# A change to a kernel

A Trainium2 kernel in Tile. Each change is traced through the code before it is run; then its result is given, and at the end why.

## The kernel

This version passes the check below. Parts that the changes do not touch are left out, as marked.

~~~python
import math
from contextlib import ExitStack
import numpy as np
import concourse.bass as bass
import concourse.tile as tile
from concourse import mybir
from concourse._compat import with_exitstack
F32 = mybir.dt.float32
F16 = mybir.dt.float16
BF16 = mybir.dt.bfloat16
I32 = mybir.dt.int32
AF = mybir.ActivationFunctionType
# ... lines 13 to 15 left out
P = 128
C = 128
V = 3 * C
R_CUT = 1.4415
N_RBF = 20
EPS = 1e-05
MAGIC = 12582912.0
TWO_PI = float(np.nextafter(np.float32(2.0 * math.pi), np.float32(0.0)))
NORM = 0.5 * math.sqrt(2.0 / R_CUT)
FEAT = 32
CHUNK = 512
WIN = 32
TPC = CHUNK // P
CPG = P // WIN
# ... lines 30 to 37 stand in the diff
LAG = 2
def by_component(ap):
    return ap.rearrange("p (k c) -> p k c", k=3)
class Shared:
    pass
@with_exitstack
def gnn_resnorm(
# ... lines 45 to 64 left out
):
    nc = tc.nc
    n_nodes, width = x.shape
    n_edges = src.shape[0]
    NB = -(-n_nodes // P)
    tail = n_nodes - (NB - 1) * P
    NCH = -(-n_edges // CHUNK)
    NGR = -(-NCH // CPG)
    NCP = NGR * CPG
    sh = Shared()
    sh.x, sh.src, sh.dst, sh.edge_attr, sh.edge_weight, sh.out = (
        x, src, dst, edge_attr, edge_weight, out,
    )
    sh.n_nodes, sh.width, sh.n_edges, sh.NB, sh.tail = n_nodes, width, n_edges, NB, tail
    sh.NCH, sh.NGR, sh.NCP = NCH, NGR, NCP
    const = ctx.enter_context(tc.tile_pool(name="const", bufs=1))
    fields = ctx.enter_context(tc.tile_pool(name="fields", bufs=1))
    front_scope = ctx.enter_context(ExitStack())
    front = front_scope.enter_context(tc.tile_pool(name="front", bufs=1))
# ... lines 84 to 97 left out
    dst_r = edge_rows(dst, 1, I32, 0, "dst_r")
    src_r = edge_rows(src, 1, I32, 0, "src_r")
    wgt_r = edge_rows(edge_weight, 1, F32, 1.0, "wgt_r")
    att_r = edge_rows(edge_attr, 3, F32, 0.0, "att_r")
    sh.store = const.tile([P, NB * width * 3 // 2], F32, name="store")
    sh.xt = sh.store[:, : NB * width].rearrange("p (b f) -> p b f", f=width)
# ... lines 104 to 110 left out
    def load(ap, shape, name):
        t = const.tile(shape, F32, name=name)
        nc.sync.dma_start(t, ap)
        return t
    room = sh.store[:, NB * width :]
    sh.w1_sb, sh.w3_sb, sh.b3_sb = room[:C, :C], room[:C, C : C + V], room[0:1, C + V : C + 2 * V]
    nc.sync.dma_start(sh.w1_sb, w1)
    sh.b1_sb = load(b1.rearrange("(p o) -> p o", o=1), [C, 1], "b1_sb")
    nc.sync.dma_start(sh.w3_sb, w3)
    nc.sync.dma_start(sh.b3_sb, b3.rearrange("(o f) -> o f", o=1))
    w2_sb = const.tile([P, V], F32)
    for i in range(GROUP):
        nc.sync.dma_start(w2_sb[i * FEAT : i * FEAT + N_RBF, :], w2)
        nc.sync.dma_start(
            w2_sb[i * FEAT + N_RBF : i * FEAT + N_RBF + 1, :], b2.rearrange("(o f) -> o f", o=1)
        )
    sh.w2_sb = w2_sb
    sh.u_sb = load(u, [C, C], "u_sb")
    sh.v_sb = load(v, [C, C], "v_sb")
    sh.wu1_sb = load(wu1.rearrange("(h p) f -> p h f", p=C), [C, 2, C], "wu1_sb")
    sh.bu1_sb = load(bu1.rearrange("(p o) -> p o", o=1), [C, 1], "bu1_sb")
    sh.wu2_sb = const.tile([C, 2, C], F32, name="wu2_sb")
    sh.bu2_sb = const.tile([P, 2, C], F32, name="bu2_sb")
    for h, first in ((0, 0), (1, 2 * C)):
        nc.sync.dma_start(sh.wu2_sb[:, h, :], wu2[:, first : first + C])
        part_of = bass.AP(
# ... lines 137 to 143 stand in the diff
    def numbers(shape, pattern, base, step, name):
        t = const.tile(shape, F32, name=name)
        nc.gpsimd.iota(
            t, pattern=pattern, base=base, channel_multiplier=step,
            allow_small_or_imprecise_dtypes=True,
        )
        return t
    lane = numbers([P, P], [[1, P]], 0, 0, "lane")
# ... lines 152 to 158 stand in the diff
    nc.vector.tensor_copy(dst_f, dst_r)
    base = front.tile([NCP, 1], F32)
    nc.vector.tensor_copy(base, dst_f[:, 0:1])
    local_r = front.tile([NCP, CHUNK], F32)
# ... lines 163 to 177 stand in the diff
    nc.gpsimd.iota(
        real, pattern=[[1, CHUNK]], base=0, channel_multiplier=CHUNK,
        allow_small_or_imprecise_dtypes=True,
    )
    nc.vector.scalar_tensor_tensor(off, real, float(n_edges), off, op0=ALU.is_lt, op1=ALU.mult)
    misses = front.tile([NCP, 1], F32)
    nc.vector.tensor_reduce(misses, off, AX.X, ALU.max)
    ones = const.tile([P, P], F32)
# ... lines 186 to 191 stand in the diff
    sh.src_f = fields.tile([P, NGR, TPC * CPG], F32, name="src_f")
    sh.node = fields.tile([P, NGR], F32, name="node")
    src_f = front.tile([NCP, CHUNK], F32)
    nc.vector.tensor_copy(src_f, src_r)
    missed_i = fields.tile([1, 1], I32)
    with tc.tile_pool(name="ps_front", bufs=3, space=PSUM) as ps_front:
        missed = ps_front.tile([1, 1], F32, bufs=1)
        nc.tensor.matmul(missed, misses, ones[:NCP, 0:1], start=True, stop=True)
        nc.vector.tensor_copy(missed_i, missed)
        def by_tile(t, col, per, to):
            tp = ps_front.tile([P, TPC, P], F32, name="tp")
            view = t.rearrange("c (i e k) -> c i e k", i=TPC, k=per)
            for i in range(TPC):
                nc.tensor.transpose(tp[:, i, :NCP], view[:, i, :, col], ident[:NCP, :NCP])
            nc.scalar.copy(
                to.rearrange("p g (i j) -> p i g j", i=TPC),
                tp[:, :, :NCP].rearrange("p i (g j) -> p i g j", j=CPG),
            )
        by_tile(src_f, 0, 1, sh.src_f)
        nc.vector.tensor_copy(sh.src_i, sh.src_f)
        by_tile(local_r, 0, 1, sh.local)
# ... lines 213 to 218 stand in the diff
            part_i[:, 1:2], part_i[:, 0:1], CPG - 1, None, op0=ALU.bitwise_and
        )
        nc.vector.tensor_scalar(
            part_i[:, 2:3], part_i[:, 0:1], WIN - 1, None, op0=ALU.bitwise_and
        )
        part_f = front.tile([P, 2], F32)
        nc.vector.tensor_copy(part_f, part_i[:, 1:3])
        group_of = front.tile([P, 1], F32)
        nc.vector.tensor_sub(group_of, part, part_f[:, 0:1])
        quarter = numbers([P, P], [[1, CPG], [0, WIN]], 0, 0, "quarter")
        spread = front.tile([NCP, P], F32)
        nc.vector.tensor_scalar(
            spread, quarter[:NCP, :], part_f[:NCP, 0:1], None, op0=ALU.is_equal
        )
        first_chunk = numbers([P, NGR], [[CPG, NGR]], 0, 0, "first_chunk")
        bases = front.tile([NCP, NGR], F32)
        nc.vector.tensor_scalar(
            bases, first_chunk[:NCP, :], group_of[:NCP, :], base, op0=ALU.is_equal, op1=ALU.mult
        )
        node_p = ps_front.tile([P, NGR], F32, bufs=1)
        nc.tensor.matmul(node_p, spread, bases, start=True, stop=True)
        nc.vector.tensor_scalar(sh.node, node_p, part_f[:, 1:2], None, op0=ALU.add)
    sh.table1 = tc.dram_tile([NB * P, V + 2 * C], F32, name="table1")
    sh.table2 = tc.dram_tile([NB * P, width], F32, name="table2")
# ... lines 243 to 248 left out
def turns(nc, rbf, r, half_n, n):
    ratio = rbf.tile([P, n], F32, name="ratio")
    nc.vector.tensor_scalar(ratio, r, 1.0 / R_CUT, 1.0, op0=ALU.mult, op1=ALU.min)
    turn = rbf.tile([P, n, N_RBF + 1], F32, name="turn")
    nc.vector.tensor_mul(
        turn[:, :, :N_RBF],
        ratio[:, :, None].to_broadcast([P, n, N_RBF]),
        half_n[:, None, :].to_broadcast([P, n, N_RBF]),
    )
    nc.vector.tensor_scalar(turn[:, :, N_RBF], ratio, 0.5, 0.25, op0=ALU.mult, op1=ALU.add)
    whole = rbf.tile([P, n, N_RBF + 1], F32, name="whole")
    nc.vector.tensor_scalar(whole, turn, MAGIC, MAGIC, op0=ALU.add, op1=ALU.subtract)
    nc.vector.tensor_sub(turn, turn, whole)
# ... lines 262 to 264 left out
    nc.scalar.activation(wave, turn, AF.Sin, scale=TWO_PI)
# ... lines 266 to 278 left out
def second_table(tc, sh):
    nc = tc.nc
    NB, width, x1, ident = sh.NB, sh.width, sh.x1, sh.ident
    with tc.tile_pool(name="upd1", bufs=1) as one, tc.tile_pool(
        name="upd2", bufs=2
    ) as two, tc.tile_pool(name="ps_upd", bufs=1, space=PSUM) as ps_upd:
# ... lines 285 to 288 left out
        for b in range(NB):
            tp = ps_upd.tile([P, 4, P], F32, name="tp", bufs=2)
# ... lines 291 to 318 left out
            np_ = ps_upd.tile([P, P], F32, name="tp", bufs=2)
# ... lines 320 to 348 left out
def normalize(tc, sh, pool, b, row, y):
# ... lines 350 to 354 left out
    scale = pool.tile([P, 1], F32, name="scale")
# ... lines 356 to 363 left out
def first_table(tc, sh):
    nc = tc.nc
    NB = sh.NB
    with tc.tile_pool(name="node1", bufs=1) as one, tc.tile_pool(
        name="node2", bufs=2
    ) as two, tc.tile_pool(name="ps_node", bufs=2, space=PSUM) as ps_node:
        s_t = one.tile([C, NB * P], F32)
        h_t = one.tile([C, NB * P], F32)
        for b0 in range(0, NB, 4):
            n = min(4, NB - b0)
            cols = slice(b0 * P, (b0 + n) * P)
            tp = ps_node.tile([P, 4 * P], F32)
            for b in range(n):
                nc.tensor.transpose(tp[:, b * P : (b + 1) * P], sh.xt[:, b0 + b, V:], sh.ident)
            nc.vector.tensor_copy(s_t[:, cols], tp[:, : n * P])
# ... lines 379 to 389 left out
def table_row(nc, sh, pp, b, row):
    nc.scalar.copy(row[:, V:], pp[:, C:])
    nc.vector.tensor_mul(
        row[:, :V].rearrange("p (k c) -> p k c", k=3),
        sh.xt[:, b, :V].rearrange("p (c k) -> p k c", k=3),
        pp[:, None, :C].to_broadcast([P, 3, C]),
    )
    nc.sync.dma_start(sh.table1[b * P : (b + 1) * P, :], row)
def windowed(tc, sh):
    nc = tc.nc
    NB, NGR, NCH, width = sh.NB, sh.NGR, sh.NCH, sh.width
    lane, ident = sh.lane, sh.ident
    last_rows = sh.n_edges - (NCH - 1) * CHUNK
# ... lines 403 to 409 stand in the diff
            return 0
        n = CHUNK if c < NCH - 1 else last_rows
        return max(0, min(P, n - i * P))
    batches = [(g, i) for g in range(NGR) for i in range(TPC) if lanes(g, i, 0)]
    NT = len(batches)
    def tiles(g, i):
        return [j for j in range(CPG) if lanes(g, i, j)]
    def runs(g, i):
        out = []
        for j in tiles(g, i):
            if out and lanes(g, i, out[-1][-1]) == lanes(g, i, j):
                out[-1].append(j)
            else:
                out.append([j])
        return [(slice(js[0], js[-1] + 1), len(js), lanes(g, i, js[0])) for js in out]
    def own(b):
        return [g for g in (2 * b, 2 * b + 1) if g < NGR]
    def last_source(b):
        return min(2 * b + 2, NGR - 1)
    def group_rows(g):
        return max(j + 1 for j in range(CPG) if lanes(g, 0, j)) * WIN
    def last_tile(g, j):
        return max(i for i in range(TPC) if lanes(g, i, j))
# ... lines 433 to 439 stand in the diff
        at = NB * width + b * width // 2
        return sh.store[:, at : at + width // 2].bitcast(BF16)
    with tc.tile_pool(name="msg", bufs=4) as pool, tc.tile_pool(
        name="rbf", bufs=1
    ) as rbf, tc.tile_pool(name="ps_work", bufs=1, space=PSUM) as ps_work, tc.tile_pool(
        name="ps_sum", bufs=1, space=PSUM
    ) as ps_sum, tc.manual_schedule():
        number = pool.tile([P, LOW], F16, name="number", bufs=1)
        nc.gpsimd.iota(
# ... lines 449 to 456 stand in the diff
        ratio = every
        quarter = pool.tile([P, 1], F32, name="quarter", bufs=1)
# ... lines 459 to 466 stand in the diff
            nc.vector.scalar_tensor_tensor(inv, every, R_CUT, inv, op0=ALU.is_lt, op1=ALU.mult)
            nc.vector.tensor_scalar(ratio, every, 1.0 / R_CUT, 1.0, op0=ALU.mult, op1=ALU.min)
            nc.vector.memset(quarter, 0.25 * TWO_PI)
            nc.scalar.activation(fade, ratio, AF.Sin, bias=quarter, scale=-0.5 * TWO_PI)
        def fades():
            nc.vector.tensor_scalar(fade, fade, NORM, NORM, op0=ALU.mult, op1=ALU.add)
# ... lines 473 to 511 stand in the diff
                if b > 0:
                    put(slice(P - WIN, P), 2, 2 * b - 1)
                if 2 * b + 2 < NGR:
                    put(slice(0, WIN), 2, 2 * b + 2)
# ... lines 516 to 525 stand in the diff
                    out=rows_t[:n, j, :],
                    out_offset=None,
                    in_=sh.table1,
                    in_offset=bass.IndirectOffsetOnAxis(
                        ap=sh.src_i[:n, g, i * CPG + j : i * CPG + j + 1], axis=0
# ... lines 531 to 550 stand in the diff
            nc.scalar.activation(args, args, AF.Sin, scale=TWO_PI)
        basis = pool.tile([P, EPG, FEAT], F32, name="basis", bufs=1)
        nc.gpsimd.memset(basis[:, :, N_RBF:], 0.0)
        nc.gpsimd.memset(basis[:, :, N_RBF], 1.0)
# ... lines 555 to 561 stand in the diff
            tp = work()
            for i in range(TPC):
                nc.tensor.transpose(
                    tp[:, i * P : (i + 1) * P],
                    basis[:, i * CPG : (i + 1) * CPG, :].rearrange("p t f -> p (t f)"), ident,
                )
            turned[g] = pool.tile([P, TPC, P], F32, name="basis_t", bufs=2)
            nc.scalar.copy(turned[g].rearrange("p i e -> p (i e)"), tp)
        def make_hot(g):
            hot = pool.tile([P, EPG, WIN], F32, name="hot", bufs=2)
            nc.vector.tensor_tensor(
                hot,
                lane[:, None, :WIN].to_broadcast([P, EPG, WIN]),
                sh.local[:, g, :, None].to_broadcast([P, EPG, WIN]),
# ... lines 576 to 578 left out
        def make_spread(g, half):
            if half == 0:
                spread[g] = pool.tile([P, EPG, 3, WIN], F32, name="spread", bufs=2)
            n = EPG // 2
            at = slice(half * n, (half + 1) * n)
            nc.vector.tensor_mul(
                spread[g][:, at],
                hots[g][:, at, None, :].to_broadcast([P, n, 3, WIN]),
                sh.attr[:, g, at, :, None].to_broadcast([P, n, 3, WIN]),
# ... lines 588 to 598 stand in the diff
            nc.scalar.activation(quarter, quarter, AF.Relu, scale=-1.0, bias=1.0)
        def edge_factors(t):
            g, i = batches[t]
            eb = ps_work.tile([P, CPG, BANK], F32, name="eb")
            for j in tiles(g, i):
                rows = slice(j * FEAT, j * FEAT + N_RBF + 1)
                nc.tensor.matmul(
                    eb[:, j, :V], turned[g][rows, i, :], sh.w2_sb[rows, :],
                    start=True, stop=True,
                )
            ebs[t] = eb
        def messages(t):
            g, i = batches[t]
            eb, rows_t = ebs.pop(t), rows_of.pop(t)
            msg = pool.tile([P, CPG, V + 2 * C], F32, name="msg", bufs=2)
            for js, n, m in runs(g, i):
                nc.vector.tensor_mul(msg[:m, js, V:], rows_t[:m, js, V:], eb[:m, js, C:V])
                nc.vector.tensor_mul(
                    msg[:m, js, :V].rearrange("p t (k c) -> p t k c", k=3),
                    rows_t[:m, js, :V].rearrange("p t (k c) -> p t k c", k=3),
                    eb[:m, js, None, :C].to_broadcast([m, n, 3, C]),
                )
            msgs[t] = msg
        def mark_sources(t):
            g, i = batches[t]
            one = pool.tile([P, CPG, LOW], F16, name="one", bufs=2)
            for js, n, m in runs(g, i):
                e = g * EPG + i * CPG + js.start
                shape = [m, n, LOW // 2, 2]
                nc.vector.tensor_tensor(
                    one[:m, js, :].rearrange("p t (l h) -> p t l h", h=2),
                    number[:m, :].rearrange("p (l h) -> p l h", h=2)[:, None].to_broadcast(shape),
                    low[:m, e : e + n, None, :].to_broadcast(shape),
                    op=ALU.is_equal,
                )
            onehots[t] = one
        def add_messages(t):
            g, i = batches[t]
            if i == 0:
                aggs[g] = ps_sum.tile([P, width], F32, name="agg")
            agg, msg, js = aggs[g], msgs.pop(t), tiles(g, i)
            for j in js:
                m = lanes(g, i, j)
                nc.tensor.matmul(
                    agg[j * WIN : (j + 1) * WIN, :], hots[g][:m, i * CPG + j, :],
                    msg[:m, j, :width], start=(i == 0), stop=False, skip_group_check=True,
                )
            for c in range(3):
                for j in js:
                    m = lanes(g, i, j)
                    nc.tensor.matmul(
                        agg[j * WIN : (j + 1) * WIN, c * C : (c + 1) * C],
                        spread[g][:m, i * CPG + j, c, :], msg[:m, j, width:],
                        start=False, stop=(i == last_tile(g, j) and c == 2),
                        skip_group_check=True,
                    )
# ... lines 655 to 723 stand in the diff
        def take_block(b):
            blk, xb = blks.pop(b), sh.xt[:, b, :]
            x1 = pool.tile([P, width], F32, name="x1", bufs=2)
            nc.vector.tensor_add(
                x1[:, :V].rearrange("p (c k) -> p k c", k=3),
                xb[:, :V].rearrange("p (c k) -> p k c", k=3),
                by_component(blk[:, :V]),
            )
            nc.vector.tensor_add(x1[:, V:], xb[:, V:], blk[:, V:])
# ... lines 733 to 756 stand in the diff
            for i in range(4):
                nc.tensor.transpose(
                    tp[:, i * P : (i + 1) * P], x1s[b][:, i * C : (i + 1) * C], ident
                )
            x_t = pool.tile([P, 4, P], F32, name="x_t", bufs=1)
            nc.scalar.copy(x_t.rearrange("p i n -> p (i n)"), tp)
            upd[b] = [x_t]
        def times_u(b):
            (x_t,) = upd[b]
            vu_p = work()
# ... lines 767 to 771 left out
            nc.scalar.copy(vu[:, 0, :], vu_p[:, :V])
            upd[b].append(vu)
        def u_times(b):
            x_t, vu = upd[b]
            vut_p = work()
# ... lines 777 to 780 left out
            nc.scalar.copy(vu[:, 1, :], vut_p[:, :V])
        def times_v(b):
            x_t, vu = upd[b]
            vv_p = work()
# ... lines 785 to 792 left out
            nc.scalar.copy(vv, vv_p[:, :V])
            upd[b].extend((vv, square))
        def over_parts(out, flat, first):
            parts = flat.rearrange("p (c k) -> p k c", k=3)
            for k in range(3):
                lhs, rhs = (parts[:, k, :], ident) if first else (ident, parts[:, k, :])
                nc.tensor.matmul(out, lhs, rhs, start=(first and k == 0), stop=(k == 2))
        def lengths(b):
            square = upd[b].pop()
            tp = work()
# ... lines 803 to 806 left out
        def hidden(b):
            x_t, vu, vv, n_t = upd[b]
            hp = work()
# ... lines 810 to 819 left out
        def factors(b):
            vu, vv, h_t = upd[b]
            sp = work()
            layer(sp[:, :C], h_t, 0, True)
            s1 = pool.tile([P, C], F32, name="s1", bufs=1)
            nc.scalar.copy(s1, sp[:, :C])
            upd[b].append(s1)
        def scale_row(b):
            vu, vv, h_t, s1 = upd[b]
            row = x1s[b][:, :V]
            nc.vector.tensor_mul(
                row.rearrange("p (c k) -> p c k", k=3),
                vu[:, 0, :].rearrange("p (c k) -> p c k", k=3),
                s1[:, :, None].to_broadcast([P, C, 3]),
# ... lines 834 to 837 left out
        def end_row(b):
            h_t, prod = upd.pop(b)
            sp = work()
            layer(sp[:, :C], h_t, 1, False)
            over_parts(sp[:, :C], prod, False)
            nc.scalar.copy(x1s[b][:, V:], sp[:, :C])
            nc.scalar.copy(table2(b, 0), x1s[b])
        def part_row(b, k):
            if k == 1:
                nc.vector.tensor_sub(x1s[b], x1s[b], table2(b, 0))
                nc.scalar.copy(table2(b, 1), x1s[b])
# ... lines 849 to 855 stand in the diff
                return ps_sum.tile([P, width], F32, name="agg")
            name, banks, k = ("adj", 2, n - 1) if n < 3 else ("eb", CPG, n - 3)
            if k == 0:
                of = ps_sum if name == "adj" else ps_work
                held[name] = of.tile([P, banks, BANK], F32, name=name)
            return held[name][:, k, :]
        def five_rows(name, bufs):
            to = pool.tile([P, CPG, V + 2 * C], F32, name=name, bufs=bufs)
            return to.rearrange("p h f -> p (h f)").rearrange("p (n f) -> p n f", f=width)
        def rows_from(ap, first, n):
# ... lines 866 to 872 stand in the diff
                nc.scalar.dma_start(to[: sh.tail, whole, :], sh.x[(NB - 1) * P :, :])
            for k in range(n):
                kept[first + k] = to[:, k, :]
        def load_rest(first):
            n = min(5, NB - first)
            to = five_rows("msg", 2)
            nc.scalar.dma_start(to[:, :n, :], rows_from(resid, first, n))
            for k in range(n):
                b = first + k
                rows = P if b < NB - 1 else sh.tail
                rest[b] = to[:, k, :]
                nc.gpsimd.tensor_add(rest[b][:rows], rest[b][:rows], kept.pop(b)[:rows])
        def add_out(b, first, end):
            if first == 0:
                accs[b] = accumulator(b)
            acc = accs[b]
# ... lines 889 to 895 stand in the diff
            row = rest.pop(b)
            nc.vector.tensor_add(row, row, accs.pop(b))
            normalize(tc, sh, pool, b, row, row)
        last_step = {}
        for t, (g, _) in enumerate(batches):
            last_step[g] = t
        first, early, late, dve = {}, {}, {}, {}
        def at(when, step, fn, *args):
            when.setdefault(step, []).append((fn, args))
        for g in range(NGR):
            at(early, last_step[g] + 1, close_group, g)
        for t, (g, i) in enumerate(batches):
            if g + 1 < NGR:
                if i == 0 and g > 0:
                    at(dve, t, make_spread, g, 1)
                elif i == 1 and g % 2 == 0:
                    at(dve, t, make_turns, g + 1, min(2, NGR - 1 - g))
                elif i == 2:
                    at(dve, t, make_basis, g + 1)
                    at(dve, t, make_hot, g + 1)
                elif i == 3:
                    at(first, t, turn_basis, g + 1)
                    at(dve, t, make_spread, g + 1, 0)
# ... lines 919 to 930 stand in the diff
            at(dve, begin, make_sel, b)
            at(late, begin + 1, sum_block, b)
# ... lines 933 to 943 stand in the diff
            at(early, begin + 8, factors, b)
            at(dve, begin + 8, scale_row, b)
            at(early, begin + 9, end_row, b)
            ends[b] = begin + 9
        for b in range(NB):
            end = ends[b]
            last = end >= NT
            at(dve, end + (0 if last else 1), part_row, b, 1)
            at(dve, end + (0 if last else 2), part_row, b, 2)
        free = last_step[NGR - 1] + 2
        for first_b in range(0, NB, 5):
            at(dve, free, load_x, first_b)
            at(dve, free + 1 if first_b + 5 < NB else ends[NB - 1] - 5, load_rest, first_b)
        old = NB - 2
        units = [(b, a) for a in range(old) for b in range(ACCS)]
        spare = [(when, step) for step in range(free, ends[NB - 1] + 1) for when in (first, early, late)]
        for n, (b, a) in enumerate(units):
            when, step = spare[n * len(spare) // len(units)]
            at(when, step, add_out, b, a, a + 1)
# ... lines 963 to 974 stand in the diff
        cutoffs()
        for k, (b0, n) in enumerate(spans):
            for b in range(n):
                nc.tensor.transpose(tp[:, k, b * P : (b + 1) * P], sh.xt[:, b0 + b, V:], ident)
            nc.scalar.copy(s_t[:, b0 * P : (b0 + n) * P], tp[:, k, : n * P])
        for k, (b0, n) in enumerate(spans):
# ... lines 981 to 993 stand in the diff
            table_factors(nc, sh, pps[b % len(pps)], h_t, b)
            table_row(nc, sh, pps[b % len(pps)], b, row[:, b % 4, :])
            if beside:
                beside.pop(0)()
        turn_basis(0)
        for i in range(TPC):
# ... lines 1000 to 1004 left out
        for t in range(max(*early, *late, *dve) + 1):
# ... lines 1006 to 1011 left out
            run(first, t)
# ... lines 1013 to 1018 left out
            run(late, t)
            run(dve, t)
        for b in range(ACCS):
            add_out(b, old, NB)
        ended = 0
        for b in range(ACCS, NB):
            upto = {0: 1, 1: 3, 2: 3}[b % ACCS]
# ... lines 1026 to 1035 left out
def _general(ctx, tc, sh):
    nc = tc.nc
    n_edges, width, NB = sh.n_edges, sh.width, sh.NB
    lane, ident = sh.lane, sh.ident
    first_table(tc, sh)
    EP = max(p for p in range(1, P + 1) if n_edges % p == 0)
    EJ = n_edges // EP
    NG = n_edges // (GROUP * P) + NB
    NT = NG * GROUP
    edges = ctx.enter_context(tc.tile_pool(name="edges", bufs=1))
    x1 = sh.x1 = sh.xt
    xt = edges.tile([P, NB, width], F32)
# ... lines 1048 to 1053 left out
    sort_pool = sort_scope.enter_context(tc.tile_pool(name="sort", bufs=1))
    dst_i = sort_pool.tile([EP, EJ], I32)
    nc.sync.dma_start(dst_i, sh.dst.rearrange("(p j) -> p j", p=EP))
    src_e = sort_pool.tile([EP, EJ], I32)
    nc.sync.dma_start(src_e, sh.src.rearrange("(p j) -> p j", p=EP))
    attr_e = sort_pool.tile([EP, EJ, 3], F32)
    nc.sync.dma_start(attr_e, sh.edge_attr.rearrange("(p j) k -> p j k", p=EP))
# ... lines 1061 to 1067 stand in the diff
    nc.gpsimd.iota(
        group_no, pattern=[[1, NG]], base=0, channel_multiplier=0,
        allow_small_or_imprecise_dtypes=True,
    )
    zeros = edges.tile([P, width], F32)
    nc.vector.memset(zeros, 0.0)
    records = tc.dram_tile([P * NT, REC], F32, name="records")
    sums1 = tc.dram_tile([NG * P, width], F32, name="sums1")
    sums2 = tc.dram_tile([NG * P, width], F32, name="sums2")
# ... lines 1077 to 1081 left out
    blk_i = sort_pool.tile([EP, EJ], I32)
    nc.vector.tensor_scalar(blk_i, dst_i, 7, None, op0=ALU.logical_shift_right)
    low_i = sort_pool.tile([EP, EJ], I32)
    nc.vector.tensor_scalar(low_i, dst_i, P - 1, None, op0=ALU.bitwise_and)
    rec_e = sort_pool.tile([EP, EJ, REC], F32)
# ... lines 1087 to 1091 left out
    mine = sort_pool.tile([EP, NB, EJ], F32)
    upto = sort_pool.tile([EP, NB, EJ], F32)
    for b in range(NB):
        nc.vector.tensor_scalar(mine[:, b, :], blk_i, float(b), None, op0=ALU.is_equal)
        nc.vector.tensor_tensor_scan(
            upto[:, b, :], ones[:EP, :EJ], mine[:, b, :], 0.0, op0=ALU.mult, op1=ALU.add
        )
    total = sort_pool.tile([EP, NB], F32)
# ... lines 1100 to 1102 left out
    first = sort_pool.tile([EP, NB], F32)
    with tc.tile_pool(name="ps_sort", bufs=1, space=PSUM) as ps_sort:
        rows_before = ps_sort.tile([EP, NB], F32)
        nc.tensor.matmul(rows_before, before[:EP, :EP], total, start=True, stop=True)
        count = ps_sort.tile([P, NB], F32)
        nc.tensor.matmul(count, ones[:EP, :P], total, start=True, stop=True)
        groups_i = edges.tile([P, NB], I32)
# ... lines 1110 to 1126 left out
    slot = sort_pool.tile([EP, EJ], F32)
# ... lines 1128 to 1135 left out
    nc.vector.scalar_tensor_tensor(row_i, lane_i, float(NT), tile_i, op0=ALU.mult, op1=ALU.add)
# ... lines 1137 to 1147 left out
    keep = edges.tile([P, NG], F32)
# ... lines 1149 to 1156 left out
    nc.vector.tensor_scalar(last_i, last_f, sh.part, None, op0=ALU.add)
# ... lines 1158 to 1169 left out
    with tc.tile_pool(name="rbf", bufs=2) as rbf:
# ... lines 1171 to 1174 left out
    def edge_sums(table, sums, begin, finish, add, pool, ps_agg):
        wide = table.shape[1]
        hots, aggs = {}, {}
# ... lines 1178 to 1185 left out
        for step in range(NT + LAG):
            t = step
            if t < NT:
                rows_t = pool.tile([P, wide], F32, name="rows_t", bufs=8)
# ... lines 1190 to 1199 left out
            if t >= 0:
                g, i = divmod(t, GROUP)
                if i == 0:
                    aggs[g] = ps_agg.tile([P, width], F32, name="agg")
# ... lines 1204 to 1218 left out
    with tc.tile_pool(name="msg", bufs=4) as pool, tc.tile_pool(
        name="ps_agg", bufs=2, space=PSUM
    ) as ps_agg, tc.tile_pool(name="ps_eb", bufs=4, space=PSUM) as ps_eb, tc.tile_pool(
        name="ps_bt", bufs=2, space=PSUM
    ) as ps_bt, tc.manual_schedule():
        basis_t, ebs, msgs = {}, {}, {}
        def turn_basis(g):
            tp = ps_bt.tile([P, P], F32, name="tp")
# ... lines 1227 to 1231 left out
        def edge_factors(t):
# ... lines 1233 to 1235 left out
            ebs[t] = ps_eb.tile([P, V], F32, name="eb")
            rows = slice(i * FEAT, i * FEAT + N_RBF + 1)
# ... lines 1238 to 1240 left out
        def begin1(t, rows_t):
# ... lines 1242 to 1247 left out
            for k in range(3):
                nc.scalar.activation(
                    along[:, k * C : (k + 1) * C], msg[:, V + C :], AF.Copy,
                    scale=slots[:, t, k : k + 1],
# ... lines 1252 to 1274 left out
    with tc.tile_pool(name="fin", bufs=3) as pool, tc.tile_pool(
# ... lines 1276 to 1290 left out
def kernel(**inputs):
# ... lines 1292 to 1294 left out
    arrays, args = {}, []
# ... lines 1296 to 1303 left out
    for i, (shape, dtype) in enumerate(_OUTS):
# ... lines 1305 to 1313 left out
~~~

## The check

Each version is built for the chip and then run in the instruction-level simulator with its race detector on. The run must end, and the outputs must be finite and agree with the reference within bounds. A version can fail by a data race, a semaphore race, a deadlock, NaN or inf, wrong values, a read of memory that it has not written, or a refusal by the build. The simulator fills memory that was never written with NaN and refuses most reads of bytes that still belong to an earlier tile. Tile gives a tile its slot at its first write; tiles of one tag take their slots in the order in which the code first writes them, while other ready work may be reordered; a deadlock over slots is found when the kernel is built.

## Change 1, to the kernel above

~~~diff
--- before.py
+++ after.py
@@ -30,8 +30,9 @@
 GSPAN = 64
 MARGIN = 16
 LOW = 256
-PARTS = 4
-FIFTH = 2.0**-11
+PARTS = 5
+SPAN = GSPAN // CPG + 2 * MARGIN
+REACH = GSPAN - GSPAN // CPG + SPAN
 REC = 8
 GROUP = 4
 LEAD = 3
@@ -137,7 +138,7 @@
             tensor=bu2.tensor, offset=bu2.offset + first, ap=[[0, P], [1, C]]
         )
         nc.sync.dma_start(sh.bu2_sb[:, h, :], part_of)
-    diff = const.tile([P, P], I32)
+    diff = front.tile([P, P], I32)
     nc.gpsimd.iota(diff, pattern=[[1, P]], base=0, channel_multiplier=-1)
     ident = const.tile([P, P], F32)
     nc.vector.tensor_scalar(ident, diff, 0.0, None, op0=ALU.is_equal)
@@ -152,7 +153,7 @@
     part = numbers([P, 1], [[0, 1]], 0, 1, "part")
     half_n = numbers([P, N_RBF], [[1, N_RBF]], 1, 0, "half_n")
     nc.vector.tensor_scalar(half_n, half_n, 0.5, None, op0=ALU.mult)
-    sh.diff, sh.ident, sh.lane, sh.part, sh.half_n = diff, ident, lane, part, half_n
+    sh.ident, sh.lane, sh.part, sh.half_n = ident, lane, part, half_n
     warm = const.tile([P, 1], F32, name="warm")
     nc.scalar.activation(warm, part, AF.Silu)
     dst_f = front.tile([NCP, CHUNK], F32)
@@ -163,15 +164,17 @@
     nc.vector.tensor_scalar(local_r, dst_f, base, None, op0=ALU.subtract)
     per_chunk = GSPAN // CPG
     share = front.tile([NCP, 1], F32)
-    nc.vector.tensor_scalar(share, part[:NCP, :], float(per_chunk), None, op0=ALU.mult)
+    nc.vector.tensor_scalar(
+        share, part[:NCP, :], float(per_chunk), float(-MARGIN), op0=ALU.mult, op1=ALU.add
+    )
     away_r = front.tile([NCP, CHUNK], F32)
     nc.vector.tensor_scalar(away_r, dst_f, share, None, op0=ALU.subtract)
     off = front.tile([NCP, CHUNK], F32)
     nc.vector.tensor_scalar(off, local_r, float(WIN - 1), None, op0=ALU.is_gt)
     for values, bound, op in (
         (local_r, 0.0, ALU.is_lt),
-        (away_r, float(-MARGIN), ALU.is_lt),
-        (away_r, float(per_chunk + MARGIN - 1), ALU.is_gt),
+        (away_r, 0.0, ALU.is_lt),
+        (away_r, float(SPAN - 1), ALU.is_gt),
     ):
         nc.vector.scalar_tensor_tensor(off, values, bound, off, op0=op, op1=ALU.max)
     real = front.tile([NCP, CHUNK], F32)
@@ -186,6 +189,7 @@
     nc.vector.memset(ones, 1.0)
     sh.ones = ones
     sh.local = fields.tile([P, NGR, TPC * CPG], F32, name="local")
+    sh.away = fields.tile([P, NGR, TPC * CPG], F32, name="away")
     sh.weight = fields.tile([P, NGR, TPC * CPG], F32, name="weight")
     sh.attr = fields.tile([P, NGR, TPC * CPG, 3], F32, name="attr")
     sh.src_i = fields.tile([P, NGR, TPC * CPG], I32, name="src_i")
@@ -213,6 +217,7 @@
         by_tile(wgt_r, 0, 1, sh.weight)
         for k in range(3):
             by_tile(att_r, k, 3, sh.attr[:, :, :, k])
+        by_tile(away_r, 0, 1, sh.away)
         part_i = front.tile([P, 3], I32)
         nc.vector.tensor_copy(part_i[:, 0:1], part)
         nc.vector.tensor_scalar(
@@ -403,7 +408,8 @@
     NP = NB * P
     BANK = 512
     EPG = TPC * CPG
-    assert NP <= (PARTS + 1) * LOW and P == 2 * GSPAN and MARGIN <= GSPAN // CPG
+    assert NP == PARTS * LOW and P == 2 * GSPAN and MARGIN <= GSPAN // CPG
+    assert LOW == 2 * P and PARTS * REACH <= BANK
     def lanes(g, i, j):
         c = g * CPG + j
         if c >= NCH:
@@ -433,7 +439,8 @@
     resid = tc.dram_tile([NP, width], F32, name="resid")
     counts_scope = ExitStack()
     keep = counts_scope.enter_context(tc.tile_pool(name="keep", bufs=1))
-    counts = keep.tile([P, NB, NB, P], F16, name="counts")
+    counts = keep.tile([P, NB, NGR * GSPAN + REACH], F16, name="counts")
+    by_group = counts.rearrange("s (p h) n -> s h p n", h=2)
     def table2(b, k):
         if k < 2:
             return sh.xt[:, b, k * width // 2 : (k + 1) * width // 2].bitcast(BF16)
@@ -449,8 +456,7 @@
             number, pattern=[[1, LOW]], base=0, channel_multiplier=0,
             allow_small_or_imprecise_dtypes=True,
         )
-        turn = counts.rearrange("s b a n -> s (b a n)").bitcast(F32)[:, : NGR * N_RBF * EPG]
-        turn = turn.rearrange("p (g n t) -> p g n t", n=N_RBF, t=EPG)
+        turn = pool.tile([P, 2, N_RBF, EPG], F32, name="turn", bufs=1)
         NE = NGR * EPG
         every = sh.weight.rearrange("p g t -> p (g t)")
         inv = pool.tile([P, V], F32, name="vv", bufs=1)[:, :NE]
@@ -459,8 +465,7 @@
         fade = pool.tile([P, NE], F32, name="fade", bufs=1)
         src_f = sh.src_f.rearrange("p g t -> p (g t)")
         low = pool.tile([P, NE, 2], F16, name="low", bufs=1)
-        column = pool.tile([P, NE], F32, name="column", bufs=1)
-        fifth_e = pool.tile([P, NE], F32, name="fifth_e", bufs=1)
+        column = sh.away.rearrange("p g t -> p (g t)")
         part = pool.tile([P, V], F32, name="square", bufs=1)[:, :NE]
         def cutoffs():
             nc.vector.reciprocal(inv, every)
@@ -473,39 +478,28 @@
             nc.vector.tensor_mul(fade, fade, inv)
         def split_sources(half):
             if half == 0:
-                nc.vector.tensor_scalar(fifth_e, src_f, PARTS * LOW - 0.5, None, op0=ALU.is_gt)
-                nc.vector.scalar_tensor_tensor(
-                    column, fifth_e, -float(PARTS * LOW), src_f, op0=ALU.mult, op1=ALU.add
-                )
                 nc.vector.tensor_scalar(
-                    part, column, 1.0 / LOW, -0.5 + 0.5 / LOW, op0=ALU.mult, op1=ALU.add
+                    part, src_f, 1.0 / LOW, -0.5 + 0.5 / LOW, op0=ALU.mult, op1=ALU.add
                 )
                 nc.vector.tensor_scalar(part, part, MAGIC, MAGIC, op0=ALU.add, op1=ALU.subtract)
                 return
             nc.vector.scalar_tensor_tensor(
                 low, part[:, :, None].to_broadcast([P, NE, 2]), -float(LOW),
-                column[:, :, None].to_broadcast([P, NE, 2]), op0=ALU.mult, op1=ALU.add,
+                src_f[:, :, None].to_broadcast([P, NE, 2]), op0=ALU.mult, op1=ALU.add,
             )
             nc.vector.scalar_tensor_tensor(
-                column, part, -float(WIN), sh.local.rearrange("p g t -> p (g t)"),
-                op0=ALU.mult, op1=ALU.subtract,
-            )
-            nc.vector.tensor_scalar(fifth_e, fifth_e, 1.0 - FIFTH, None, op0=ALU.mult)
-            nc.vector.scalar_tensor_tensor(
-                column, column, 4.0, fifth_e, op0=ALU.mult, op1=ALU.add
-            )
-        place = pool.tile([P, NB, 3, 2], F16, name="place", bufs=1)
-        beside_s = pool.tile([P, 2, width], F32, name="beside_s", bufs=1)
-        beside_l = pool.tile([P, 2, NP], F16, name="beside_l", bufs=1)
-        nc.gpsimd.memset(beside_s, 0.0)
-        nc.gpsimd.memset(beside_l, 0.0)
+                column, part, -float(SPAN), column, op0=ALU.mult, op1=ALU.subtract
+            )
+        place = pool.tile([P, NB, 3], F32, name="place", bufs=1)
+        flank = pool.tile([P, width], F32, name="flank", bufs=1)
+        nc.gpsimd.memset(flank, 0.0)
         def find_places():
             nc.vector.memset(place, -1.0)
             for b in range(NB):
                 def put(rows, slot, g):
                     nc.vector.tensor_scalar(
-                        place[rows, b, slot, :], sh.node[rows, g : g + 1].to_broadcast([rows.stop - rows.start, 2]),
-                        float(-b * P), None, op0=ALU.add,
+                        place[rows, b, slot : slot + 1], sh.node[rows, g : g + 1], float(-b * P), None,
+                        op0=ALU.add,
                     )
                 for n, g in enumerate(own(b)):
                     put(slice(0, group_rows(g)), n, g)
@@ -516,10 +510,10 @@
         def work():
             return ps_work.tile([P, BANK], F32, name="work")
         rows_of, msgs, onehots, turned, hots, spread = {}, {}, {}, {}, {}, {}
-        aggs, adjs, sums, links, ebs, pairs, both_of = {}, {}, {}, {}, {}, {}, {}
+        aggs, adjs, sums, ebs, pairs = {}, {}, {}, {}, {}
         def gather(t):
             g, i = batches[t]
-            rows_t = pool.tile([P, CPG, V + 2 * C], F32, name="rows_t", bufs=3)
+            rows_t = pool.tile([P, CPG, V + 2 * C], F32, name="rows_t", bufs=4)
             for j in tiles(g, i):
                 n = lanes(g, i, j)
                 nc.gpsimd.indirect_dma_start(
@@ -531,20 +525,14 @@
                     ),
                 )
             rows_of[t] = rows_t
-        def start_turns(g, n):
+        def make_turns(g, n):
             shape = [P, n, N_RBF, EPG]
             share = ratio[:, g * EPG : (g + n) * EPG].rearrange("p (g t) -> p g t", t=EPG)
             nc.vector.tensor_mul(
-                turn[:, g : g + n], share[:, :, None, :].to_broadcast(shape),
+                turn[:, :n], share[:, :, None, :].to_broadcast(shape),
                 sh.half_n[:, None, :, None].to_broadcast(shape),
             )
-        def start_sine(g, k):
-            nc.scalar.activation(
-                turn[:, g:, k, :], ratio[:, g * EPG :].rearrange("p (g t) -> p g t", t=EPG),
-                AF.Copy, scale=0.5 * (k + 1),
-            )
-        def make_turns(g, n):
-            args = turn[:, g : g + n].rearrange("p g n t -> p (g n t)")
+            args = turn[:, :n].rearrange("p g n t -> p (g n t)")
             whole = rbf.tile([P, 2 * N_RBF * EPG], F32, name="whole")[:, : n * N_RBF * EPG]
             nc.vector.tensor_scalar(whole, args, MAGIC, MAGIC, op0=ALU.add, op1=ALU.subtract)
             nc.vector.tensor_sub(args, args, whole)
@@ -555,7 +543,7 @@
         def make_basis(g):
             nc.vector.tensor_mul(
                 basis[:, :, :N_RBF],
-                turn[:, g].rearrange("p n t -> p t n"),
+                turn[:, (g + 1) % 2 if g else 0].rearrange("p n t -> p t n"),
                 fade[:, g * EPG : (g + 1) * EPG, None].to_broadcast([P, EPG, N_RBF]),
             )
         def turn_basis(g):
@@ -588,11 +576,11 @@
             )
         def make_pair(g, i):
             if i == 0:
-                pairs[g] = pool.tile([P, EPG, PARTS * WIN], F16, name="pair", bufs=2)
+                pairs[g] = pool.tile([P, EPG, PARTS * SPAN], F16, name="pair", bufs=2)
             pair = pairs[g]
             for e in range(i * CPG, (i + 1) * CPG):
                 nc.scalar.activation(
-                    pair[:, e, :], number[:, : PARTS * WIN], AF.Abs, scale=4.0,
+                    pair[:, e, :], number[:, : PARTS * SPAN], AF.Abs,
                     bias=column[:, g * EPG + e : g * EPG + e + 1],
                 )
             quarter = pair[:, i * CPG : (i + 1) * CPG, :].rearrange("p t f -> p (t f)")
@@ -655,69 +643,60 @@
         def count_links(t):
             g, i = batches[t]
             if i == 0:
-                adjs[g] = ps_sum.tile([P, PARTS * LOW], F32, name="adj")
+                adjs[g] = ps_sum.tile([P, 2, BANK], F32, name="adj")
             adj, one, js = adjs[g], onehots.pop(t), tiles(g, i)
-            for k in range(PARTS):
-                first = i == 0 and k * LOW % BANK == 0
+            for h in range(2):
+                to = adj[:, h, : PARTS * REACH].rearrange("s (p n) -> s p n", n=REACH)
                 for j in js:
                     m = lanes(g, i, j)
+                    at = j * (GSPAN // CPG)
                     nc.tensor.matmul(
-                        adj[j * WIN : (j + 1) * WIN, k * LOW : (k + 1) * LOW],
-                        pairs[g][:m, i * CPG + j, k * WIN : (k + 1) * WIN], one[:m, j, :],
-                        start=first, stop=(i == last_tile(g, j)), skip_group_check=True,
+                        to[:, :, at : at + SPAN], one[:m, j, h * P : (h + 1) * P],
+                        pairs[g][:m, i * CPG + j, :].rearrange("e (p n) -> e p n", n=SPAN),
+                        start=(i == 0 and j == js[0]), stop=(i == last_tile(g, j)),
+                        skip_group_check=True,
                     )
         def close_group(g):
             rows = group_rows(g)
             t = pool.tile([P, width], F32, name="sums", bufs=3)
             nc.scalar.copy(t[:rows, :], aggs.pop(g)[:rows, :])
             sums[g] = t
-            link = pool.tile([P, NP], F16, name="link", bufs=4)
-            adj = adjs.pop(g)
-            nc.scalar.copy(link[:rows, LOW:BANK], adj[:rows, LOW:BANK])
-            nc.scalar.copy(link[:rows, BANK : PARTS * LOW], adj[:rows, BANK:])
-            links[g] = link
-            both_of[g] = adj
-        def split_first(g):
-            rows, link = group_rows(g), links[g]
-            both = both_of.pop(g)[:rows, :LOW]
-            nc.vector.tensor_scalar(link[:rows, :LOW], both, MAGIC, MAGIC, op0=ALU.add, op1=ALU.subtract)
-            n = NP - PARTS * LOW
-            nc.vector.tensor_sub(
-                link[:rows, PARTS * LOW :], both[:, :n], link[:rows, :n]
-            )
+            adj = adjs[g][:, :, : PARTS * REACH].rearrange("s h (p n) -> s h p n", n=REACH)
+            new = REACH - GSPAN if g else 0
+            nc.scalar.copy(
+                by_group[:, :, :, g * GSPAN + new : g * GSPAN + REACH], adj[:, :, :, new:]
+            )
+        def add_counts(g):
+            adj = adjs.pop(g)[:, :, : PARTS * REACH].rearrange("s h (p n) -> s h p n", n=REACH)
+            if g:
+                to = by_group[:, :, :, g * GSPAN : (g + 1) * GSPAN - (2 * GSPAN - REACH)]
+                nc.vector.tensor_add(to, to, adj[:, :, :, : REACH - GSPAN])
         def hand_over(g):
             if g % 2 == 0 and g > 0:
-                rows, slot = slice(0, WIN), (g // 2 - 1) % 2
+                rows = slice(0, WIN)
             elif g % 2 and (g + 1) // 2 < NB and group_rows(g) == P:
-                rows, slot = slice(P - WIN, P), (g + 1) // 2 % 2
+                rows = slice(P - WIN, P)
             else:
                 return
-            nc.sync.dma_start(beside_s[rows, slot, :], sums[g][rows, :])
-            nc.sync.dma_start(beside_l[rows, slot, :], links[g][rows, :])
+            nc.sync.dma_start(flank[rows, :], sums[g][rows, :])
         sels, x1s = {}, {}
-        def operands(b, of, beside):
-            out = [(n, group_rows(g), of[g]) for n, g in enumerate(own(b))]
-            out.append((2, P, beside[:, b % 2, :]))
-            return out
         def make_sel(b):
-            small = pool.tile([P, 3, P], F16, name="sel_s", bufs=1)
-            shape = [P, 3, P // 2, 2]
+            sel = pool.tile([P, 3, P], F32, name="sel", bufs=1)
             nc.vector.tensor_tensor(
-                small.rearrange("p k (n h) -> p k n h", h=2),
-                number[:, :P].rearrange("p (n h) -> p n h", h=2)[:, None].to_broadcast(shape),
-                place[:, b, :, None, :].to_broadcast(shape),
+                sel,
+                lane[:, None, :].to_broadcast([P, 3, P]),
+                place[:, b, :, None].to_broadcast([P, 3, P]),
                 op=ALU.is_equal,
             )
-            sel = pool.tile([P, 3, P], F32, name="sel", bufs=1)
-            nc.scalar.copy(sel, small)
-            sels[b] = sel, small
+            sels[b] = sel
         blks = {}
         def sum_block(b):
             blk = work()
-            of = operands(b, sums, beside_s)
+            of = [(n, group_rows(g), sums[g]) for n, g in enumerate(own(b))]
+            of.append((2, P, flank))
             for k, (n, rows, t) in enumerate(of):
                 nc.tensor.matmul(
-                    blk, sels[b][0][:rows, n, :], t[:rows, :],
+                    blk, sels[b][:rows, n, :], t[:rows, :],
                     start=(k == 0), stop=(k == len(of) - 1),
                 )
             blks[b] = blk
@@ -733,24 +712,6 @@
             x1s[b] = x1
         def keep_rest(b):
             nc.sync.dma_start(resid[b * P : (b + 1) * P, :], x1s[b])
-        def count_block(b, first):
-            out = work()
-            of = operands(b, links, beside_l)
-            n_src = min(BANK // P, NB - first)
-            for a in range(n_src):
-                for k, (n, rows, t) in enumerate(of):
-                    nc.tensor.matmul(
-                        out[:, a * P : (a + 1) * P],
-                        t[:rows, (first + a) * P : (first + a + 1) * P],
-                        sels[b][1][:rows, n, :], start=(k == 0), stop=(k == len(of) - 1),
-                        skip_group_check=True,
-                    )
-            to = counts[:, b, first : first + n_src, :].rearrange("p a n -> p (a n)")
-            fifth = first * P >= PARTS * LOW
-            assert fifth or (first + n_src) * P <= PARTS * LOW
-            nc.scalar.activation(
-                to, out[:, : n_src * P], AF.Copy, scale=1.0 / FIFTH if fifth else 1.0
-            )
         upd = {}
         def turn_nodes(b):
             tp = work()
@@ -849,7 +810,7 @@
             else:
                 nc.vector.tensor_sub(table2(b, 2), x1s.pop(b), table2(b, 1))
         accs, rest, kept, held = {}, {}, {}, {}
-        ACCS = 1 + PARTS * LOW // BANK + CPG
+        ACCS = 1 + 2 + CPG
         def accumulator(b):
             n = b % ACCS
             if n == 0:
@@ -866,7 +827,7 @@
             return ap[first * P : (first + n) * P, :].rearrange("(n p) f -> p n f", p=P)
         def load_x(first):
             n = min(5, NB - first)
-            to = five_rows("rows_t", 3)
+            to = five_rows("rows_t", 4)
             whole = n if first + n < NB else n - 1
             nc.scalar.dma_start(to[:, :whole, :], rows_from(sh.x, first, whole))
             if whole < n:
@@ -889,7 +850,7 @@
             for a in range(first, end):
                 for k in range(3):
                     nc.tensor.matmul(
-                        acc, counts[:, b, a, :], table2(a, k),
+                        acc, counts[:, a, MARGIN + b * P : MARGIN + (b + 1) * P], table2(a, k),
                         start=(a == 0 and k == 0), stop=(a == NB - 1 and k == 2),
                     )
         def end_out(b):
@@ -919,12 +880,9 @@
                 at(early, t, make_pair, g + 1, i)
         at(dve, last_step[NGR - 2] + 1, make_spread, NGR - 1, 1)
         at(dve, TPC, find_places)
-        at(dve, 0, start_turns, 1, 2)
-        for k in range(N_RBF):
-            at(late, 1 + k * 4 // N_RBF, start_sine, 3, k)
         begin, ends = 0, {}
         for g in range(NGR):
-            at(dve, last_step[g] + 1, split_first, g)
+            at(dve, last_step[g] + 1, add_counts, g)
             at(dve, last_step[g] + (1 if g % 2 == 0 else 6), hand_over, g)
         for b in range(NB):
             begin = max(last_step[last_source(b)] + 1, begin + 5)
@@ -933,11 +891,8 @@
             at(dve, begin + 2, take_block, b)
             at(dve, begin + 3, keep_rest, b)
             at(early, begin + 3, turn_nodes, b)
-            at(late, begin + 3, count_block, b, 0)
             at(early, begin + 4, times_u, b)
-            at(late, begin + 4, count_block, b, BANK // P)
             at(early, begin + 5, u_times, b)
-            at(late, begin + 5, count_block, b, 2 * BANK // P)
             at(early, begin + 6, times_v, b)
             at(early, begin + 7, lengths, b)
             at(late, begin + 7, hidden, b)
@@ -963,12 +918,12 @@
         def run(when, step):
             for fn, args in when.get(step, []):
                 fn(*args)
-        both = pool.tile([P, CPG, V + 2 * C], F32, name="rows_t", bufs=3)
+        both = pool.tile([P, CPG, V + 2 * C], F32, name="rows_t", bufs=4)
         both = both.rearrange("p h f -> p (h f)")
         s_t, h_t = both[:, :NP], both[:, NP : 2 * NP]
         tp = ps_work.tile([P, CPG, BANK], F32, name="eb")
         wk, agg = work(), ps_sum.tile([P, width], F32, name="agg")
-        adj = ps_sum.tile([P, PARTS * LOW], F32, name="adj")
+        adj = ps_sum.tile([P, 2, BANK], F32, name="adj")
         spans = [(b0, min(4, NB - b0)) for b0 in range(0, NB, 4)]
         hps = [tp[:, 3, :], wk, agg]
         assert len(spans) == len(hps)
@@ -981,13 +936,12 @@
             cols = slice(b0 * P, (b0 + n) * P)
             nc.tensor.matmul(hps[k][:, : n * P], sh.w1_sb, s_t[:, cols], start=True, stop=True)
             nc.scalar.activation(h_t[:, cols], hps[k][:, : n * P], AF.Silu, bias=sh.b1_sb)
-        start_turns(0, 1)
         make_turns(0, 1)
         beside = [
             fades, lambda: make_basis(0), lambda: make_hot(0), lambda: make_spread(0, 0),
             lambda: make_spread(0, 1), lambda: split_sources(0), lambda: split_sources(1),
         ]
-        pps = [adj[:, :V], adj[:, BANK : BANK + V], tp[:, 0, :V], tp[:, 1, :V], tp[:, 2, :V]]
+        pps = [adj[:, 0, :V], adj[:, 1, :V], tp[:, 0, :V], tp[:, 1, :V], tp[:, 2, :V]]
         for b in range(NB):
             if b % 4 == 0:
                 row = pool.tile([P, CPG, V + 2 * C], F32, name="msg", bufs=2)
@@ -1061,7 +1015,9 @@
     weight_e = sort_pool.tile([EP, EJ], F32)
     nc.sync.dma_start(weight_e, sh.edge_weight.rearrange("(p j) -> p j", p=EP))
     before = edges.tile([P, P], F32)
-    nc.vector.tensor_scalar(before, sh.diff, 0.0, None, op0=ALU.is_gt)
+    diff = sort_pool.tile([P, P], I32)
+    nc.gpsimd.iota(diff, pattern=[[1, P]], base=0, channel_multiplier=-1)
+    nc.vector.tensor_scalar(before, diff, 0.0, None, op0=ALU.is_gt)
     ones = sort_pool.tile([P, EJ], F32)
     nc.vector.memset(ones, 1.0)
     group_no = edges.tile([P, NG], F32)
~~~

### Trace

1. Hunks in order.
- Constants: PARTS 5, SPAN 16+32 = 48, REACH 64-16+48 = 96. FIFTH is gone.
- `diff` moves to `front`. `sh.diff` is gone, and `_general` builds its own.
- `share` takes -MARGIN and the bounds on `away_r` shift. `sh.away` is new and filled by `by_tile`.
- Asserts: NP == 1280 and 5*96 <= 512.
- `counts` becomes [P, NB, NGR*64+96] F16, with view `by_group`.
- `turn` is its own tile of two groups. `column` is `sh.away`. `fifth_e` goes.
- `place` is F32. `flank` replaces `beside_s` and `beside_l`.
- `rows_t` has 4 bufs. `pair` is 240 wide.
- `count_links` now writes source rows by destination columns into `adj` [P,2,512].
- `close_group` and `add_counts` fill `counts`. `link`, `split_first`, `count_block` and `sel_s` are removed.
- `add_out` reads `counts[:, a, MARGIN + b*P : ...]`.

2. Do the front bounds keep their meaning? `share` = 16c-16, so `away_r` = dst-16c+16. The old range -16..31 becomes 0..47, which matches `< 0.0` and `> SPAN - 1`. `ident` reads `diff` straight after its iota, while `front` is open. `_general` writes its new `diff` before `before` reads it. These close.

3. Is the pair one-hot right? `column` = -48*part - away. Abs(number + column) followed by Relu(1-x) gives 1 only at n = 48*part + away. The largest n is 4*48+47 = 239, inside `number`'s 256 columns. Bias `column` is a [P,1] F32 operand. The in-place `scalar_tensor_tensor` is aligned element for element. Sources split as part = s//256 and low = s%256. With h = low//128, block = 2*part+h, which is what `"s (p h) n -> s h p n"` expresses for NB = 10.

4. Matmul shape. Stationary `one[:m, j, h*P:(h+1)*P]` is [m,128] and moving is [m,5,48], so 240 outputs. `at` = 0, 16, 32, 48, so the last window ends at 96 = REACH. Bank h uses 480 of its 512 columns, so no output crosses a bank. `start` is true once per bank, at i=0 and j=js[0]. The Trainium skill's PSUM page says `first_mm` clears the bits of the whole bank over the written quadrants, and later matmuls overwrite where the bit is clear and add where it is set. With M=128 all quadrants are covered. Overlapping windows j=0 (0..47) and j=1 (16..63) therefore add correctly.

5. Do columns land where `add_out` reads? The column is 64g+16j+away = 16c+dst-16c+16 = dst+16. Block b reads 16+128b up to 144+128b, and b=9 ends at 1296. For g=0 the copy covers 0..95. For g=1, `new`=32, so it covers 96..159, and `add_counts` adds the first 32 columns to 64..95, already written by g=0. For g=10 the copy covers 672..735 and the add 640..671. With NGR=20, g=19 copies 1248..1311 and adds at 1216..1247. No doubling and no gap.

6. Could `adj` be reused before `add_counts` reads it? `split_first` read the same tile at `last_step[g] + 1` on the `dve` list. `add_counts` stands at that place, so its read falls in the same program position relative to the next `adj`. The new `tensor_add` has one PSUM input only, and its views have three free dimensions. At the end `accumulator` takes `adj` from step `free` = last+2, after `add_counts(NGR-1)`. This closes.

7. Is single `flank` overwritten too early? With four steps per group, block b<9 begins at 8b+12 and `sum_block` runs late at 8b+13. Top rows from g=2b+2 arrive on dve at 8b+12. The bottom rows for the next block, g=2b+1, are handed over at 8b+7+6 = 8b+13 on dve, and `run(dve, t)` follows `run(late, t)`. Block 8 reads at 77 and the g=17 write at 77 follows it. Block 9 finds stale top rows, but `place` stays -1 there, so `sel` is zero against finite sums. Middle rows are memset. This closes.

8. `turn` slots. make_turns(1,2) is in g=0, i=1, after basis 0. Basis 1 uses slot (1+1)%2 = 0 and basis 2 uses slot 1. make_turns(3,2) comes at g=2, i=1, after basis 2 at g=1, i=2. This closes.

9. Space. Growth: `rows_t` 10240, `pair` 7168, `turn` 2560, `counts` 1920 and `away` 1280, in all 23168 bytes. Savings: `link` 10240, flank against beside 7168, `column` and `fifth_e` 2560, `sel_s` 768, `diff` 512, in all 21248. The net is +1920 bytes with NGR = 20. The full total cannot be formed. `adj` stays at two banks.

10. What of a last group with fewer than four chunks? `lanes` returns 0 for c >= NCH, and `tiles` drops those j. The old copies were bounded by `group_rows(g)`. The new copy reads `adj[:, :, :, new:]`, columns 32..95, with no such bound. Were NCH = 79, g=19 would have j = 0, 1, 2, whose windows end at 48+32 = 80. Columns 80..95 of each part would be unwritten in this `adj` tile and still hold g=18's data. The copy would read them although `add_out` stops at 1296, which is local column 80. No printed line clears them: `start=True` clears bits, not data, and no memset touches `adj`.

11. Does NCH = 80 hold? n_edges is not printed. The windows advance 16 nodes per 512 edges, about 32 edges a node. A full last group needs about 40449 to 40960 edges, hence roughly 1265 to 1280 nodes. The surviving code treats a short tail (`whole = n if ... else n - 1`, `sh.tail`), unequal lanes (`runs`, `last_rows`) and short groups (`group_rows`). That care points to a ragged size, though it does not prove one. With 19 groups the hole would be larger: columns 1248..1295 of `counts` would be read unwritten by block 9.

12. Weighing. The arithmetic, reuse order and bank rules close for full groups. The one opening is the unbounded copy of `adj` in the last `close_group`. It is certain if the last group is short and absent if NCH = 80. The size is hidden, and the ragged-size handling tips the forecast towards a refused read of bytes left by the earlier `adj` tile. A pass remains quite possible.

Verdict before the run: it reads memory that it has not written, or goes out of bounds (chance of passing: 47 in 100).

### Result

The version read memory that it had not written, or went out of bounds.

~~~text
RuntimeError: Attempt to read data for psum tensor adj_5412 (id: 222) accessed memory that's potentially conflicting with
  - adj_5177 (line 646, id: 210)
~~~

## Trying a fix

Step 10 found it: the read of adj_5412 is the copy in close_group, and adj_5177, made at line 646, is likely the preceding group's tile. The copy needs the short group's written end, and the columns of counts past that end need zeros, as step 11 implies.

~~~diff
--- before.py
+++ after.py
@@ -435,4 +435,6 @@
     def group_rows(g):
         return max(j + 1 for j in range(CPG) if lanes(g, 0, j)) * WIN
+    def group_reach(g):
+        return (group_rows(g) // WIN - 1) * (GSPAN // CPG) + SPAN
     def last_tile(g, j):
         return max(i for i in range(TPC) if lanes(g, i, j))
@@ -494,4 +496,5 @@
         flank = pool.tile([P, width], F32, name="flank", bufs=1)
         nc.gpsimd.memset(flank, 0.0)
+        nc.gpsimd.memset(counts[:, :, (NGR - 1) * GSPAN + group_reach(NGR - 1) :], 0.0)
         def find_places():
             nc.vector.memset(place, -1.0)
@@ -663,7 +666,7 @@
             sums[g] = t
             adj = adjs[g][:, :, : PARTS * REACH].rearrange("s h (p n) -> s h p n", n=REACH)
-            new = REACH - GSPAN if g else 0
+            new, end = REACH - GSPAN if g else 0, group_reach(g)
             nc.scalar.copy(
-                by_group[:, :, :, g * GSPAN + new : g * GSPAN + REACH], adj[:, :, :, new:]
+                by_group[:, :, :, g * GSPAN + new : g * GSPAN + end], adj[:, :, :, new:end]
             )
         def add_counts(g):
~~~

Three, two or one chunks end at column 80, 64 or 48, and the copy now stops there. The first 32 columns that add_counts reads are always written by the first window. The memset covers disjoint columns of counts, so block 9 reads zeros wherever no window reaches. No tile is added, so space is unchanged. The main risk is a numerical or ordering fault in add_out or the last blocks that this refusal hid. Chance of passing: 85 in 100.

The patched version passed the check.

The run confirms that bounding the copy in `close_group` removes the refused read, so the patch cures the fault and keeps the change whole; it was not run on a chip. The memset was not tested alone. "the columns of counts past that end need zeros" is false for 79 chunks: with `NGR` = 20 they are 1296..1375, and `add_out` stops before 1296. Only fewer chunks would make block 9 read zeroed columns.

## Why change 1 failed

The check's own rule decides the case: most reads of bytes that still belong to an earlier tile are refused, and the copy in `close_group` is such a read. Before the change every window of a tile filled whole rows of `adj`, and the copies were bounded by `group_rows(g)`, so a dropped tile left rows that no copy touched. The change moved the tile index from rows to columns and left the column end open.

On a chip, likely only the checker objects (not run). With 79 chunks the stale counts land in `counts` columns 1296..1311, while `add_out` for block 9 stops before 1296. The PSUM page says `first_mm` clears bits and leaves data, so the old counts would be copied and never used.

The trace in hindsight. The forecast was right. Steps 10 and 11 decided it. Recounted: 1216+96 = 1312 and 1216+80 = 1296; 79*512+1 = 40449; growth 23168 less savings 21248 gives 1920 bytes.

Step 11 rested on a guess from ragged-size handling, because n_edges is not printed. The result bears out that the last group was short. It does not fix NCH at 79: the patched version's memset would also cover the columns that block 9 reads with fewer chunks, so its pass leaves open whether the 19-group hole of step 11 existed. The space total, left open in step 9, fitted, since the build reached the simulator.

To carry over. When a change moves the per-tile index of a PSUM accumulator from partitions to column windows, recompute the evacuation's column bound for a last group with missing tiles, because the old row bound no longer covers it.
